# A change to a kernel

A Trainium2 kernel in Tile. Each change is traced through the code before it is run; then its result is given, and at the end why.

## The inputs

From the reference program:

~~~python
kernel_name = 'mk_flamingo_gated_d1_seqx_r2_ee6b0b'
~~~

The reference program's inputs, by name, type and shape:

~~~text
x: float32 [32, 100, 512]
ctx_1024: float32 [32, 722, 512]
mask_BxS2_bk1: bool [32, 722]
g_xattn: float32 [1]
g_ffn: float32 [1]
L0_xattn_W: float32 [512, 512]
L0_xattn_final_v: float32 [1, 512]
L0_ffn_clip_x: float32 [1]
L0_ffn_clip_down: float32 [1]
L0_ffn_w_gate: float32 [1408, 512]
L0_ffn_w_up: float32 [1408, 512]
L0_ffn_w_down: float32 [512, 1408]
~~~

## The kernel

This version passes the check below.

~~~python
import math
from contextlib import ExitStack
from functools import partial
from heapq import heapify, heappop, heappush
from itertools import cycle
from types import GeneratorType
import concourse.bass as bass
import concourse.tile as tile
from concourse import mybir
from concourse.masks import make_identity
from concourse._compat import with_exitstack
F32 = mybir.dt.float32
F32R = mybir.dt.float32r
BF16 = mybir.dt.bfloat16
I32 = mybir.dt.int32
U8 = mybir.dt.uint8
AF = mybir.ActivationFunctionType
ALU = mybir.AluOpType
AX = mybir.AxisListType
PSUM = bass.MemoryType.PSUM
P = 128
B, S, D = 32, 100, 512
S2 = 722
NL = 4
FF = 1408
NFC = D // P
NIC = FF // P
GB = 4
NG = B // GB
NP = B // 2
TB = GB * S
NT = B * S
NTT = NT // P
LN_EPS = 1e-5
QMAX = 127.0
MAGIC = 12582912.0
MASKED = -1e30
NO_SYNC = mybir.DependencyInfo(mybir.DependencyClass.NoSync, mybir.DependencyReason.DATA)
def _plan():
    order = [r for g in range(NG) for r in (g, B // 2 - 1 - g, B // 2 + g, B - 1 - g)]
    caps = []
    for r in order:
        u = (B - r) / (B + 1)
        c = S2 // 4 * (u + 0.75 * math.sqrt(u * (1.0 - u) / (B + 2))) + 1.0
        caps.append(min(S2 // 4, 2 * math.ceil(c / 2)))
    return order, caps
ORDER, CAPS = _plan()
NKG = [sum(CAPS[g * GB : (g + 1) * GB]) for g in range(NG)]
KMAX = max(CAPS)
NX = 16
def run_events(events):
    heap = list(events)
    heapify(heap)
    n = len(heap)
    while heap:
        time, _, fn = heappop(heap)
        gen = fn()
        if not isinstance(gen, GeneratorType):
            continue
        delay = next(gen, None)
        if delay is not None:
            heappush(heap, (time + delay, n, partial(resumed, gen)))
            n += 1
def resumed(gen):
    return gen
def finished(gen):
    while True:
        try:
            next(gen)
        except StopIteration as end:
            return end.value
def first_key(i):
    return sum(CAPS[i // GB * GB : i])
class Common:
    def __init__(self, nc, **kw):
        self.nc = nc
        self.__dict__.update(kw)
    def ln_stats(self, pool, src, mv, b):
        nc = self.nc
        st = pool.tile([S, nc.vector.BN_STATS_DIM], F32, tag="bnst", name=f"bnst{b}")
        nc.vector.bn_stats(st, src)
        nc.vector.bn_aggr(mv[:, b, :], st)
    def ln_rstd(self, mv, rstd, b0, n):
        nc, sl = self.nc, slice(b0, b0 + n)
        nc.gpsimd.tensor_scalar(rstd[:, sl], mv[:, sl, 1], LN_EPS, 1.0, ALU.add, ALU.mult)
        nc.gpsimd.tensor_tensor(rstd[:, sl], rstd[:, sl], self.nhalf[:, :n], ALU.pow)
    def ln_apply(self, dst, src, mv, rstd, b):
        self.nc.vector.tensor_scalar(dst, src, mv[:, b, 0:1], rstd[:, b : b + 1], ALU.subtract, ALU.mult)
    def weight_tile(self, pool, ps, src, row0, width, scale_col, dst, slots=None):
        nc = self.nc
        pieces = [(c, min(D, width - c)) for c in range(0, width, D)]
        name = f"{dst.name}_{row0}"
        ws, wqs, inv = {}, {}, {}
        def load(k):
            c, n = pieces[k]
            ws[k] = next(slots)[:, :n] if slots else pool.tile([P, n], F32, tag="wnat", bufs=4, name=f"wn_{name}_{c}")
            nc.sync.dma_start(out=ws[k], in_=src[row0 : row0 + P, c : c + n])
        def scale():
            big = pool.tile([P, len(pieces)], F32, tag="wbig", name=f"wb_{name}")
            for k in range(len(pieces)):
                nc.vector.tensor_reduce(big[:, k : k + 1], ws[k], AX.X, ALU.max, apply_absolute_value=True)
            if len(pieces) > 1:
                nc.vector.tensor_reduce(big[:, 0:1], big, AX.X, ALU.max)
            nc.vector.tensor_scalar_mul(scale_col, big[:, 0:1], 1.0 / QMAX)
            inv[0] = pool.tile([P, 1], F32, tag="winv", name=f"wi_{name}")
            nc.vector.reciprocal(inv[0], scale_col)
        def quantise(k):
            c, n = pieces[k]
            w = ws.pop(k)
            wqs[k] = pool.tile([P, n], BF16, tag="wq", bufs=4, name=f"wq_{name}_{c}")
            nc.gpsimd.tensor_scalar(w, w, inv[0], MAGIC, ALU.mult, ALU.add)
            nc.gpsimd.tensor_scalar(wqs[k], w, -MAGIC, 1.0, ALU.add, ALU.mult)
        def transpose(k):
            c0, m = pieces[k][0] // P, pieces[k][1] // P
            wq = wqs.pop(k)
            tp = ps.tile([P, m, P], BF16, tag="misc", name=f"wtp_{name}_{c0}")
            for c in range(m):
                nc.tensor.transpose(tp[:, c, :], wq[:, c * P : (c + 1) * P], self.identb)
            yield 0.3
            nc.scalar.copy(dst[:, c0 : c0 + m, row0 : row0 + P], tp)
        return load, scale, [(partial(quantise, k), partial(transpose, k)) for k in range(len(pieces))]
    def start(self, pool):
        self.xs = [t.rearrange("p (j c s) -> p j c s", j=GB, c=NFC) for t in
                   (self.raw_ctx[:, : GB * NFC * S], self.wT.rearrange("p c d -> p (c d)")[:, : GB * NFC * S])]
        tiles = [pool.tile([S, D], F32, name=f"x{n}") for n in range(NX)]
        self.xr = {i: tiles[i % NX] for i in range(B)}
        self.mv1 = pool.tile([S, B, 2], F32, name="mv1")
        self.rstd1 = pool.tile([S, B], F32, name="rstd1")
        self.mv2 = pool.tile([S, B, 2], F32, name="mv2")
        self.rstd2 = pool.tile([S, B], F32, name="rstd2")
    def load_batch(self, i):
        return self.nc.values_load_multi_w_load_instructions(
            self.perm[0:1, i : i + 1], engines=[mybir.EngineType.SP], min_val=0, max_val=B - 1,
            skip_runtime_bounds_check_because="a batch's index, by its rank")
    def batch(self, i):
        if i not in self.regs:
            self.regs[i] = self.load_batch(i)[1][0]
        return self.regs[i]
    def load_x(self, i):
        self.nc.sync.dma_start(out=self.xr[i], in_=self.x[bass.ds(self.batch(i), 1)].rearrange("o p d -> p (o d)"))
    def load_ctx(self, i):
        k0, n = first_key(i) * NFC, CAPS[i] * NFC
        self.nc.sync.dma_start(
            out=self.raw_ctx[:, k0 : k0 + n],
            in_=self.ctx_t[bass.ds(self.batch(i), 1), :, S2 * NFC - n :].rearrange("o p n -> p (o n)"))
    def load_xs(self, g):
        self.nc.sync.dma_start(
            out=self.xs[g % 2], in_=self.xn2_dram[g * GB : (g + 1) * GB].rearrange("j p (c s) -> p j c s", c=NFC))
    def out_scale(self, pool, ps):
        nc = self.nc
        sdp = ps.tile([P, D], F32, tag="misc", name="sdp")
        for c in range(NFC):
            dg = pool.tile([P, P], F32, tag="dg", name=f"dg{c}")
            nc.gpsimd.tensor_scalar(dg, self.ident, self.sd[:, c : c + 1], 1.0, ALU.mult, ALU.mult)
            nc.tensor.matmul(sdp[:, c * P : (c + 1) * P], self.ones, dg, start=True, stop=True)
            yield 0.5
        nc.vector.tensor_scalar_mul(self.oscale, sdp, self.tanh_f)
    def x2_prep(self, pool, ps, xn, i):
        nc = self.nc
        tp = ps.tile([P, NFC, S], F32, tag="misc", name=f"x2tp{i}")
        for c in range(NFC):
            nc.tensor.transpose(tp[:, c, :], xn[:, c * P : (c + 1) * P], self.ident[:S, :S])
        t = pool.tile([P, NFC * S], F32, tag="xs2", name=f"xs2_{i}")
        tp = tp.rearrange("p c s -> p (c s)")
        yield 0.4
        nc.scalar.copy(t, tp)
        nc.vector.tensor_reduce(self.amax[:, i : i + 1], tp, AX.X, ALU.max, apply_absolute_value=True)
        return lambda: nc.sync.dma_start(out=self.xn2_dram[i], in_=t)
    def weight_work(self):
        c = self
        work = [(c.w_gate, i * P, D, c.sg[:, i : i + 1], c.wgT) for i in range(NIC)]
        work += [(c.w_up, i * P, D, c.su[:, i : i + 1], c.wuT) for i in range(NIC)]
        work += [(c.w_down, i * P, FF, c.sd[:, i : i + 1], c.wdT) for i in range(NFC)]
        return work
def general_attention(tc, cm, apool):
    nc = tc.nc
    KC = (S2 + P - 1) // P
    KLAST = S2 - (KC - 1) * P
    NFULL = (KC - 1) * P
    HALVES = ((0, 362), (362, 360))
    with ExitStack() as es:
        p2 = es.enter_context(tc.tile_pool(name="gp2", bufs=2))
        ps_k = es.enter_context(tc.tile_pool(name="gps_k", bufs=2, space=PSUM))
        ps_1 = es.enter_context(tc.tile_pool(name="gps_1", bufs=1, space=PSUM))
        wT = cm.wT
        ctxT, vnat, msk, qT, kT, prob, pv, sums = ({} for _ in range(8))
        xr = cm.xr
        def load_x(g):
            for i in range(g * GB, (g + 1) * GB):
                cm.load_x(i)
        def load_ctx(b):
            v = cm.batch(b)
            c = p2.tile([P, S2 * NFC], F32, tag="ctxT", name=f"gctxT{b}")
            nc.sync.dma_start(out=c, in_=cm.ctx_t[bass.ds(v, 1)].rearrange("o p n -> p (o n)"))
            m = p2.tile([S, S2], U8, tag="mask", name=f"gmask{b}")
            nc.sync.dma_start(out=m, in_=cm.mask[bass.ds(v, 1), :].to_broadcast([S, S2]))
            t = p2.tile([P, KC, D], F32, tag="vnat", name=f"gvnat{b}")
            nc.sync.dma_start(out=t[:, : KC - 1, :],
                              in_=cm.ctx_nat[bass.ds(v, 1), :NFULL, :].rearrange("o (c p) d -> p (o c) d", p=P))
            nc.sync.dma_start(out=t[:KLAST, KC - 1, :],
                              in_=cm.ctx_nat[bass.ds(v, 1), NFULL:, :].rearrange("o p d -> p (o d)"))
            ctxT[b], msk[b], vnat[b] = c.rearrange("p (k c e) -> p k c e", c=NFC, e=2), m, t
        def ln1(g):
            for j in range(GB):
                cm.ln_stats(p2, xr[g * GB + j], cm.mv1, g * GB + j)
            cm.ln_rstd(cm.mv1, cm.rstd1, g * GB, GB)
        def ln2(g):
            cm.ln_rstd(cm.mv2, cm.rstd2, g * GB, GB)
            for j in range(GB):
                b = g * GB + j
                cm.ln_apply(xr[b], xr[b], cm.mv2, cm.rstd2, b)
                finished(cm.x2_prep(p2, ps_1, xr[b], b))()
        def q_pair(pr):
            xnT = p2.tile([P, NFC, 2 * S], F32, tag="xnT", name=f"gxnT{pr}", bufs=1)
            for j in range(2):
                b = 2 * pr + j
                xn = p2.tile([S, D], F32, tag="xn", name=f"gxn{b}")
                cm.ln_apply(xn, xr[b], cm.mv1, cm.rstd1, b)
                tp = ps_1.tile([P, NFC, S], F32, tag="misc", name=f"gxtp{b}")
                for c in range(NFC):
                    nc.tensor.transpose(tp[:, c, :], xn[:, c * P : (c + 1) * P], cm.ident[:S, :S])
                nc.scalar.copy(xnT[:, :, j * S : (j + 1) * S], tp)
            q = p2.tile([P, NL, 2 * S], F32, tag="qT", name=f"gqT{pr}")
            for lp in range(NL // 2):
                qp = ps_1.tile([P, 2, 2 * S], F32, tag="misc", name=f"gqp{pr}_{lp}")
                for k in range(2):
                    l = 2 * lp + k
                    for c in range(NFC):
                        nc.tensor.matmul(qp[:, k, :], wT[:, c, l * P : (l + 1) * P], xnT[:, c, :],
                                         start=(c == 0), stop=(c == NFC - 1))
                for k in range(2):
                    l = 2 * lp + k
                    nc.vector.tensor_scalar(q[:, l, :], qp[:, k, :], 0.0, cm.fv[:, l : l + 1], ALU.max, ALU.mult)
            qT[pr] = q
        def k_proj(b, l):
            k = p2.tile([P, S2], F32, tag="kT", name=f"gkT{b}_{l}", bufs=3)
            for k0, n in HALVES:
                kp = ps_k.tile([P, n], F32, tag="kp", name=f"gkp{b}_{l}_{k0}")
                for c in range(NFC):
                    nc.tensor.matmul(kp, wT[:, c, l * P : (l + 1) * P],
                                     ctxT[b][:, k0 // 2 : (k0 + n) // 2, c, :],
                                     start=(c == 0), stop=(c == NFC - 1))
                if k0 == 0:
                    nc.scalar.activation(k[:, :n], kp, AF.Relu)
                else:
                    nc.vector.tensor_scalar_max(k[:, k0:], kp, 0.0)
            kT[b, l] = k
        def scores(b, l):
            k, pr = kT.pop((b, l)), b // 2
            sp = ps_1.tile([S, 2, 512], F32, tag="sc", name=f"gsc{b}_{l}")
            e = p2.tile([S, S2], F32, tag="prob", name=f"gprob{b}_{l}", bufs=3)
            for a, (k0, n) in enumerate(HALVES):
                nc.tensor.matmul(sp[:, a, :n], qT[pr][:, l, (b % 2) * S : (b % 2 + 1) * S], k[:, k0 : k0 + n],
                                 start=True, stop=True)
            for a, (k0, n) in enumerate(HALVES):
                nc.vector.scalar_tensor_tensor(e[:, k0 : k0 + n], msk[b][:, k0 : k0 + n], MASKED, sp[:, a, :n],
                                               ALU.mult, ALU.add)
            nmax = p2.tile([S, 1], F32, tag="nmax", name=f"gnmax{b}_{l}")
            nc.vector.tensor_reduce(nmax, e, AX.X, ALU.max, negate=True)
            if l == 0:
                sums[b] = p2.tile([S, NL], F32, tag="sums", name=f"gsums{b}")
            nc.scalar.activation(e, e, AF.Exp, bias=nmax, accum_out=sums[b][:, l : l + 1])
            prob[b, l] = e
        def prob_t(b, l):
            e = prob.pop((b, l))
            tp = ps_1.tile([P, 2, 512], F32, tag="pT", name=f"gpT{b}_{l}")
            eT = p2.tile([P, KC, S], F32, tag="eT", name=f"geT{b}_{l}")
            for c in range(KC - 1):
                nc.tensor.transpose(tp[:, 0, c * S : (c + 1) * S], e[:, c * P : (c + 1) * P], cm.ident[:S, :S])
            nc.tensor.transpose(tp[:KLAST, 1, :S], e[:, (KC - 1) * P :], cm.ident[:S, :S])
            nc.vector.tensor_copy(eT[:, : KC - 1, :].rearrange("p c s -> p (c s)"), tp[:, 0, : (KC - 1) * S])
            nc.scalar.copy(eT[:KLAST, KC - 1, :], tp[:KLAST, 1, :S])
            return eT
        def attend(b, l, eT):
            if l == 0:
                pv[b] = ps_1.tile([S, D], F32, tag="pv", name=f"gpv{b}")
            cols = slice(l * P, (l + 1) * P)
            for c in range(KC):
                kc = P if c < KC - 1 else KLAST
                nc.tensor.matmul(pv[b][:, cols], eT[:kc, c, :], vnat[b][:kc, c, cols],
                                 start=(c == 0), stop=(c == KC - 1))
            if l == NL - 1:
                r = p2.tile([S, NL], F32, tag="r", name=f"gr{b}")
                nc.vector.reciprocal(r, sums.pop(b))
                nc.vector.tensor_scalar_mul(r, r, cm.tanh_x[:S])
                for ll in range(NL):
                    cols = slice(ll * P, (ll + 1) * P)
                    nc.vector.scalar_tensor_tensor(xr[b][:, cols], pv[b][:, cols], r[:, ll : ll + 1], xr[b][:, cols],
                                                   ALU.mult, ALU.add)
                nc.sync.dma_start(out=cm.x2_dram[b], in_=xr[b])
                cm.ln_stats(p2, xr[b], cm.mv2, b)
        weights = cm.weight_work()
        load_ctx(0)
        load_x(0)
        load_x(1)
        load_ctx(1)
        ln1(0)
        ln1(1)
        steps = [(b, l) for b in range(B) for l in range(NL)]
        n = len(steps)
        for i in range(n + 2):
            if i < n:
                b, l = steps[i]
                k_proj(b, l)
                if i == 0:
                    q_pair(0)
            eT = prob_t(*steps[i - 2]) if i >= 2 else None
            if 1 <= i <= n:
                scores(*steps[i - 1])
            if i >= 2:
                pb, pl = steps[i - 2]
                attend(pb, pl, eT)
                if pl == NL - 1:
                    if pb + 2 < B:
                        load_ctx(pb + 2)
                    if pb % GB == GB - 1:
                        g = pb // GB
                        ln2(g)
                        if g + 2 < NG:
                            load_x(g + 2)
                            ln1(g + 2)
            if i < n:
                if b % 2 == 1 and l == 1 and b // 2 + 1 < B // 2:
                    q_pair(b // 2 + 1)
                elif weights and b >= 2:
                    load, scale, parts = cm.weight_tile(p2, ps_1, *weights.pop(0))
                    for k in range(len(parts)):
                        load(k)
                    scale()
                    for quantise, transpose in parts:
                        quantise()
                        finished(transpose())
        assert not weights
        finished(cm.out_scale(p2, ps_1))
        cm.load_xs(0)
        cm.load_xs(1)
def short_attention(tc, cm, apool):
    nc = tc.nc
    with ExitStack() as es:
        p2 = es.enter_context(tc.tile_pool(name="w2", bufs=2))
        ps = es.enter_context(tc.tile_pool(name="wps", bufs=2, space=PSUM))
        nmask = p2.tile([B, KMAX], BF16, name="nmask", bufs=1)
        cH, cL, xn1, xT, qT, kT, val, prob, xn2, store, bias = ({} for _ in range(11))
        xr = cm.xr
        raw_ctx = cm.raw_ctx
        nb = apool.tile([S, B], F32, name="nb")
        wH = apool.tile([P, NFC, D], F32R, name="wH")
        wL = apool.tile([P, NFC, D], F32R, name="wL")
        def split_w(l):
            cols = slice(l * P, (l + 1) * P)
            nc.scalar.copy(wH[:, :, cols], cm.wT[:, :, cols])
            yield 0.6
            nc.vector.tensor_tensor(wL[:, :, cols], cm.wT[:, :, cols], wH[:, :, cols].bitcast(F32), ALU.subtract)
        def load_v(i):
            v, val[i] = cm.batch(i), []
            for c in range(chunks(i)):
                t = p2.tile([P, D], F32, tag="v", name=f"v{i}_{c}", bufs=11)
                k0 = S2 - (chunks(i) - c) * P
                nc.sync.dma_start(out=t, in_=cm.ctx_nat[bass.ds(v, 1), k0 : k0 + P, :].rearrange("o p d -> p (o d)"))
                val[i].append(t)
        def chunks(i):
            return (CAPS[i] + P - 1) // P
        def split_ctx(g, each=False):
            cH[g] = p2.tile([P, NFC, NKG[g]], F32R, tag="cH", name=f"cH{g}", bufs=1)
            cL[g] = p2.tile([P, NFC, NKG[g]], F32R, tag="cL", name=f"cL{g}", bufs=1)
            pieces = [(first_key(i), CAPS[i]) for i in range(g * GB, (g + 1) * GB)] if each else [(0, NKG[g])]
            for k0, n in pieces:
                r = raw_ctx[:, k0 * NFC : (k0 + n) * NFC].rearrange("p (k c e) -> p c k e", c=NFC, e=2)
                H, L = (t[g][:, :, k0 : k0 + n].rearrange("p c (k e) -> p c k e", e=2) for t in (cH, cL))
                nc.scalar.copy(H, r)
                yield 0.7 if each else 1.5
                nc.vector.tensor_tensor(L, r, H.bitcast(F32), ALU.subtract)
        def normalise(dst, src, i, rstd):
            nc.scalar.activation(dst, src, AF.Identity, bias=nb[:, i : i + 1], scale=rstd[:, i : i + 1])
        def stats(i, mv, rstd):
            cm.ln_stats(p2, xr[i], mv, i)
            yield 0.7
            cm.ln_rstd(mv, rstd, i, 1)
            nc.gpsimd.tensor_scalar(nb[:, i : i + 1], mv[:, i, 0:1], rstd[:, i : i + 1], -1.0, ALU.mult, ALU.mult)
        def warm_up(n):
            t = ps.tile([P, P], F32, tag="misc", name="warm")
            for _ in range(n):
                nc.tensor.matmul(t, cm.ones, cm.ident, start=True, stop=True)
        def ln1(i):
            return stats(i, cm.mv1, cm.rstd1)
        def x_apply(i):
            xn1[i] = p2.tile([S, D], F32, tag="xn2" if i in (2, 3) else "xn", name=f"xn{i}")
            normalise(xn1[i], xr[i], i, cm.rstd1)
        def x_prep(i):
            g, j = i // GB, i % GB
            if j == 0:
                xT[g] = tuple(p2.tile([P, NFC, TB], F32R, tag=f"xT{n}", name=f"xT{n}{g}", bufs=1) for n in "HL")
            xn = xn1.pop(i)
            tp = ps.tile([P, NFC, S], F32, tag="sc" if i in (2, 3) else "misc", name=f"xtp{i}")
            for c in range(NFC):
                nc.tensor.transpose(tp[:, c, :], xn[:, c * P : (c + 1) * P], cm.ident[:S, :S])
            H, L = (t[:, :, j * S : (j + 1) * S] for t in xT[g])
            yield 0.42
            nc.scalar.copy(H, tp)
            yield 0.42
            nc.vector.tensor_tensor(L, tp, H.bitcast(F32), ALU.subtract)
        def project(dst, l, H, L):
            cols = slice(l * P, (l + 1) * P)
            terms = [(w, t, c) for w, t in ((wH, H), (wL, H), (wH, L)) for c in range(NFC)]
            for n, (w, t, c) in enumerate(terms):
                nc.tensor.matmul(dst, w[:, c, cols], t[:, c, :], start=(n == 0), stop=(n == len(terms) - 1))
        def q_proj(g, l):
            if l == 0:
                qT[g] = p2.tile([P, NL, TB], F32, tag="qT", name=f"qT{g}")
            qp = ps.tile([P, TB], F32, tag="kp", name=f"qp{g}_{l}")
            project(qp, l, *xT[g])
            yield 2.1
            nc.vector.tensor_scalar(qT[g][:, l, :], qp, 0.0, cm.fv[:, l : l + 1], ALU.max, ALU.mult)
        def k_proj(g, l):
            if l == 0:
                kT[g] = p2.tile([P, NL, NKG[g]], F32, tag="kT", name=f"kT{g}")
            kp = ps.tile([P, NKG[g]], F32, tag="kp", name=f"kp{g}_{l}")
            project(kp, l, cH[g], cL[g])
            yield 2.1
            nc.scalar.activation(kT[g][:, l, :], kp, AF.Relu)
        units = [(i, h0, NL // chunks(i)) for i in range(B) for h0 in range(0, NL, NL // chunks(i))]
        of_group = [[n for n, u in enumerate(units) if u[0] // GB == g] for g in range(NG)]
        def scores(n):
            i, h0, nh = units[n]
            g, j, c = i // GB, i % GB, CAPS[i]
            w, k0 = chunks(i) * P, first_key(i)
            sp = ps.tile([S, nh, w], F32, tag="sc", name=f"sc{n}")
            nc.tensor.matmul(sp[:, :, :c], cm.pick[:, i : i + 1].to_broadcast([B, S]),
                             nmask[:, KMAX - c :].rearrange("b (o k) -> b o k", o=1).to_broadcast([B, nh, c]),
                             start=True, stop=False)
            for h in range(nh):
                nc.tensor.matmul(sp[:, h, :c], qT[g][:, h0 + h, j * S : (j + 1) * S], kT[g][:, h0 + h, k0 : k0 + c],
                                 start=False, stop=(h == nh - 1))
            e = p2.tile([S, nh, w], F32, tag="e", name=f"e{n}", bufs=3)
            if c < w:
                nc.gpsimd.memset(e[:, :, : w - c], 0.0)
            yield 0.88
            nmax = p2.tile([S, nh], F32, tag="nmax", name=f"nmax{n}")
            nc.vector.tensor_reduce(nmax, sp[:, :, :c], AX.X, ALU.max, negate=True)
            yield 0.42
            sums = p2.tile([S, nh], F32, tag="sums", name=f"sums{n}", bufs=3)
            for h in range(nh):
                nc.scalar.activation(e[:, h, w - c :], sp[:, h, :c], AF.Exp, bias=nmax[:, h : h + 1],
                                     accum_out=sums[:, h : h + 1])
            prob[n] = e, sums
        def prob_t(n):
            e, sums = prob[n]
            e = e.rearrange("s h k -> s (h k)")
            tp = ps.tile([P, 4, S], F32, tag="pT", name=f"pT{n}", bufs=1)
            for c in range(4):
                nc.tensor.transpose(tp[:, c, :], e[:, c * P : (c + 1) * P], cm.ident[:S, :S])
            eT = p2.tile([P, 4, S], F32, tag="eT", name=f"eT{n}")
            yield 0.35
            nc.scalar.copy(eT, tp)
            r = p2.tile([S, units[n][2], 1], F32, tag="r", name=f"r{n}")
            nc.vector.reciprocal(r[:, :, 0], sums)
            nc.vector.tensor_scalar_mul(r, r, cm.tanh_x[:S])
            prob[n] = eT, r
        def attend(n):
            i, h0, nh = units[n]
            eT, r = prob.pop(n)
            m = chunks(i)
            pv = ps.tile([S, nh, P], F32, tag="pv", name=f"pv{n}", bufs=1)
            for h in range(nh):
                cols = slice((h0 + h) * P, (h0 + h + 1) * P)
                for c in range(m):
                    nc.tensor.matmul(pv[:, h, :], eT[:, h * m + c, :], val[i][c][:, cols],
                                     start=(c == 0), stop=(c == m - 1))
            yield 0.88
            t = p2.tile([S, nh, P], F32, tag="av", name=f"av{n}")
            nc.vector.tensor_tensor(t, pv, r.to_broadcast([S, nh, P]), ALU.mult)
            yield 0.63
            xs = xr[i][:, h0 * P : (h0 + nh) * P]
            nc.gpsimd.tensor_tensor(xs, xs, t.rearrange("s h d -> s (h d)"), ALU.add)
        def ln2(i):
            return stats(i, cm.mv2, cm.rstd2)
        def x2_apply(i):
            xn2[i] = p2.tile([S, D], F32, tag="xn2", name=f"xn2_{i}")
            normalise(xn2[i], xr[i], i, cm.rstd2)
        def x2_prep(i):
            store[i] = yield from cm.x2_prep(p2, ps, xn2.pop(i), i)
        def store_x2(i):
            nc.sync.dma_start(out=cm.x2_dram[i], in_=xr[i])
        def store_xn2(i):
            store.pop(i)()
        ev = []
        def at(time, fn, *a):
            ev.append((time, len(ev), partial(fn, *a)))
        U = 3.5
        starts = [0.0] + [20.0 + 8 * U * g for g in range(NG)]
        nc.vector.tensor_scalar_mul(nmask, cm.mrow[:, S2 - KMAX :], MASKED)
        for g in range(NG):
            t0, t1 = starts[g], starts[g + 1]
            first = GB * g
            if g == 0:
                at(-9.0, warm_up, 10)
                for l in range(NL):
                    at((-8.0, -0.5, 1.0, 1.6)[l], split_w, l)
                at(-7.0, split_ctx, 0, True)
                for j in range(GB):
                    at(-9.0, cm.load_x, j)
                    at(-0.4 + 0.4 * j, ln1, j)
                    at(2.4 + 0.8 * j, x_apply, j)
                    at((3.9, 5.7, 5.8, 5.9)[j], x_prep, j)
                for l in range(NL):
                    at(2.0 * l, k_proj, 0, l)
                    at(7.9 + 2.0 * l, q_proj, 0, l)
            else:
                before = starts[g - 1]
                at(t0 + 0.2, split_ctx, g)
                for l in range(NL):
                    at(t0 + U * l, q_proj, g, l)
                    at(t0 + U * (l + 4), k_proj, g, l)
                for j in range(GB):
                    if g == 1:
                        at(6.0 + 2.0 * j, ln1, first + j)
                        at(13.0 + 1.2 * j, x_apply, first + j)
                        at(14.8 + 1.2 * j, x_prep, first + j)
                    else:
                        at(before + U * (1.0 + 1.0 * j), ln1, first + j)
                        at(before + U * (3.0 + 1.0 * j), x_apply, first + j)
                        at(before + U * (4.1 + 1.0 * j), x_prep, first + j)
            for j in range(GB):
                i = first + j
                if g > 0:
                    at(starts[g - 1] + (-6.0 if g == 1 else U * (-3.5 + j)), cm.load_x, i)
                    at(starts[g - 1] + (0.5 + j if g == 1 else U * (2.0 + 0.3 * j)), cm.load_ctx, i)
                at(t0 + (12.0 + j if g == 0 else U * (3.5 + 1.3 * j)), load_v, i)
            nu = len(of_group[g])
            step = 8 * U / nu if g + 1 < NG else 3.0
            for k, n in enumerate(of_group[g]):
                i = units[n][0]
                t = t1 + 0.3 + step * k
                at(t, scores, n)
                at(t + 4.5, prob_t, n)
                at(t + 8.0, attend, n)
                if k + 1 == nu or units[of_group[g][k + 1]][0] != i:
                    late = 0.0 if g + 1 == NG else 1.0
                    at(t + 10.5 + late, ln2, i)
                    at(t + 13.0 + 2 * late, x2_apply, i)
                    at(t + 15.0 + 4 * late, x2_prep, i)
                    at(t + 12.0 + 2 * late, store_x2, i)
                    at(t + 17.0 + 5 * late, store_xn2, i)
        work = cm.weight_work()
        slots = cycle([cm.wT[:, c, :] for c in range(NFC)])
        t, dt = 4.0, (starts[NG] - 12.0) / sum((w[2] + D - 1) // D for w in work)
        for w in work:
            load, scale, steps = cm.weight_tile(p2, ps, *w, slots=slots)
            for k in range(len(steps)):
                at(t + k * dt, load, k)
            last = t + (len(steps) - 1) * dt
            at(last + 4.0, scale)
            for k, (quantise, transpose) in enumerate(steps):
                at(last + 5.5 + k * dt, quantise)
                at(last + 10.0 + k * dt, transpose)
            t += len(steps) * dt
        at(t + 14.0, cm.out_scale, p2, ps)
        at(starts[NG] + 14.0, cm.load_xs, 0)
        at(starts[NG] + 15.0, cm.load_xs, 1)
        with tc.manual_schedule():
            run_events(ev)
def ffn(tc, cm, es_w):
    with ExitStack() as ctx:
        _ffn(ctx, tc, cm, es_w)
def _ffn(ctx, tc, cm, es_w):
    nc = tc.nc
    ident, ones, nmagic, pmagic, amax = cm.ident, cm.ones, cm.nmagic, cm.pmagic, cm.amax
    sg, su, wgT, wuT, wdT = cm.sg, cm.su, cm.wgT, cm.wuT, cm.wdT
    hpool = ctx.enter_context(tc.tile_pool(name="h", bufs=1))
    h = hpool.tile([P, NIC, NT], F32, name="h")
    hmax = cm.hmax
    def global_scale(ps, parts, sig, k):
        mx, gm, sc, inv = (cm.small[:, 4 * k + j : 4 * k + j + 1] for j in range(4))
        nc.vector.tensor_reduce(mx, parts, AX.X, ALU.max)
        nc.vector.tensor_scalar_mul(cm.diag, ident, mx)
        every = ps.tile([P, P], F32, name=f"every{k}", tag="gs", bufs=1)
        nc.tensor.matmul(every, ones, cm.diag, start=True, stop=True)
        nc.vector.tensor_reduce(gm, every, AX.X, ALU.max)
        nc.vector.tensor_scalar(sc, gm, sig, 1.0 / QMAX, ALU.mult, ALU.mult)
        nc.vector.reciprocal(inv, sc)
        return sc, inv
    def quantise(q, t, inv, on_act, last):
        if on_act:
            nc.scalar.activation(t, t, AF.Identity, bias=pmagic, scale=inv)
        else:
            nc.vector.tensor_scalar(t, t, inv, MAGIC, ALU.mult, ALU.add)
        nc.vector.tensor_scalar(t, t, MAGIC + QMAX, MAGIC - QMAX - 1.0, ALU.min, ALU.max)
        if last is nc.scalar:
            nc.scalar.activation(q, t, AF.Identity, bias=nmagic)
        else:
            last.tensor_scalar(q, t, -MAGIC, 1.0, ALU.add, ALU.mult)
    with tc.tile_pool(name="ffn", bufs=2) as fp, tc.tile_pool(name="ps_f", bufs=3, space=PSUM) as ps_f:
        xq = {}
        def quantise_x(g, parts):
            xq[g] = fp.tile([P, GB, NFC, S], BF16, name=f"xq{g}", tag="xq")
            n = NFC // parts
            for c in range(0, NFC, n):
                quantise(xq[g][:, :, c : c + n, :], cm.xs[g % 2][:, :, c : c + n, :], sx_inv,
                         parts == 1 or c > 0, nc.vector if parts > 1 else nc.gpsimd)
        sx, sx_inv = global_scale(ps_f, amax, cm.sig_x, 0)
        sgx = fp.tile([P, NIC], F32, name="sgx", bufs=1)
        sux = fp.tile([P, NIC], F32, name="sux", bufs=1)
        quantise_x(0, NFC)
        nc.vector.tensor_scalar_mul(sgx, sg, sx)
        nc.vector.tensor_scalar_mul(sux, su, sx)
        for g in range(NG):
            for i in range(NIC):
                gp = ps_f.tile([P, TB], F32, name=f"gp{g}_{i}", tag="gp")
                up = ps_f.tile([P, TB], F32, name=f"up{g}_{i}", tag="up")
                for dst, w in ((gp, wgT), (up, wuT)):
                    for c in range(NFC):
                        nc.tensor.matmul(dst, w[:, c, i * P : (i + 1) * P], xq[g][:, :, c, :],
                                         start=(c == 0), stop=(c == NFC - 1))
                hs = h[:, i, g * TB : (g + 1) * TB]
                sl = fp.tile([P, TB], F32, name=f"sl{g}_{i}", tag="sl")
                nc.scalar.activation(sl, gp, AF.Silu, scale=sgx[:, i : i + 1])
                nc.vector.scalar_tensor_tensor(hs, up, sux[:, i : i + 1], sl, ALU.mult, ALU.mult)
                nc.vector.tensor_reduce(hmax[:, g * NIC + i : g * NIC + i + 1], hs, AX.X, ALU.max,
                                        apply_absolute_value=True)
                if i == 2 and g + 1 < NG:
                    quantise_x(g + 1, 1)
                if i == 4 and g + 2 < NG:
                    cm.load_xs(g + 2)
    es_w.close()
    with tc.tile_pool(name="o", bufs=4) as op, tc.tile_pool(name="ps_o", bufs=4, space=PSUM) as ps_o:
        sh, sh_inv = global_scale(ps_o, hmax, cm.sig_d, 1)
        oscale = cm.oscale
        x2 = {}
        def load2(t):
            x2[t] = op.tile([P, D], F32, name=f"x2_{t}", tag="x2")
            nc.sync.dma_start(out=x2[t], in_=cm.x2_dram.rearrange("b s d -> (b s) d")[t * P : (t + 1) * P, :])
        for t in range(3):
            load2(t)
        stored, reg = [], {}
        for t in range(NTT):
            hs = h[:, :, t * P : (t + 1) * P]
            hq = op.tile([P, NIC, P], BF16, name=f"hq{t}", tag="hq", bufs=3)
            if t == 0:
                for i in range(0, NIC, 3):
                    n = min(3, NIC - i)
                    quantise(hq[:, i : i + n, :], hs[:, i : i + n, :], sh_inv, i > 0, nc.vector)
                nc.gpsimd.tensor_scalar(oscale, oscale, sh, 1.0, ALU.mult, ALU.mult)
            else:
                quantise(hq, hs, sh_inv, t % 2 == 1, nc.scalar)
            if t + 3 < NTT:
                load2(t + 3)
            o = ps_o.tile([P, D], F32, name=f"o{t}", tag="o", bufs=3)
            for i in range(NIC):
                nc.tensor.matmul(o, hq[:, i, :], wdT[:, i, :], start=(i == 0), stop=(i == NIC - 1))
            os = op.tile([P, D], F32, name=f"os{t}", tag="os")
            nc.vector.tensor_tensor(os, o, oscale, ALU.mult)
            nc.gpsimd.tensor_tensor(os, os, x2.pop(t), ALU.add)
            for i in range(t * P // S, ((t + 1) * P - 1) // S + 1):
                if i not in reg:
                    loads, (reg[i],) = cm.load_batch(i)
                    if len(stored) > 4:
                        tc.add_manual_dep(loads[0].ins, stored[-4].name, NO_SYNC, reason="registers are few")
                r0, r1 = max(i * S, t * P), min((i + 1) * S, (t + 1) * P)
                d = nc.sync.dma_start(
                    out=cm.out[bass.ds(reg[i], 1), r0 - i * S : r1 - i * S, :].rearrange("o s d -> s (o d)"),
                    in_=os[r0 - t * P : r1 - t * P, :])
                tc.declare_no_dep(d.ins, group="out", reason="the places of different batches differ")
                tc.add_to_no_dep_group("out", d.ins)
                stored.append(d.ins)
@with_exitstack
def gated_xattn_ffn(ctx: ExitStack, tc: tile.TileContext, x, ctx_nat, ctx_t, mask, plan, g_xattn, g_ffn,
                    w_t, final_v, clip_x, clip_down, w_gate, w_up, w_down, out):
    nc = tc.nc
    const = ctx.enter_context(tc.tile_pool(name="const", bufs=1))
    dram = ctx.enter_context(tc.tile_pool(name="dram", bufs=1, space=bass.MemoryType.DRAM))
    x2_dram = dram.tile([B, S, D], F32, name="x2d", tag="x2d")
    xn2_dram = dram.tile([B, P, NFC * S], F32, name="xn2d", tag="xn2d")
    ident = const.tile([P, P], F32, name="ident")
    identb = const.tile([P, P], BF16, name="identb")
    ones = const.tile([P, P], F32, name="ones")
    nmagic = const.tile([P, 1], F32, name="nmagic")
    pmagic = const.tile([P, 1], F32, name="pmagic")
    nhalf = const.tile([S, GB], F32, name="nhalf")
    amax = const.tile([P, B], F32, name="amax")
    raw = const.tile([P, 4], F32, name="raw")
    act = const.tile([P, 4], F32, name="act")
    tanh_x, tanh_f, sig_x, sig_d = (act[:, j : j + 1] for j in range(4))
    fv = const.tile([P, NL], F32, name="fv")
    sg = const.tile([P, NIC], F32, name="sg")
    su = const.tile([P, NIC], F32, name="su")
    sd = const.tile([P, NFC], F32, name="sd")
    wdT = const.tile([P, NIC, D], BF16, name="wdT")
    wT = const.tile([P, NFC, D], F32, name="wT")
    flag = const.tile([1, 1], I32, name="flag")
    perm = const.tile([1, B], I32, name="perm")
    hmax = const.tile([P, NG * NIC], F32, name="hmax")
    small = const.tile([P, 8], F32, name="small")
    diag = const.tile([P, P], F32, name="diag")
    oscale = const.tile([P, D], F32, name="oscale")
    mrow = const.tile([B, S2], U8, name="mrow")
    pick = const.tile([B, B], BF16, name="pick")
    raw_ctx = const.tile([P, max(NKG) * NFC], F32, name="raw_ctx")
    cm = Common(nc, regs={}, perm=perm, raw_ctx=raw_ctx, ident=ident, identb=identb, ones=ones, nhalf=nhalf, nmagic=nmagic,
                pmagic=pmagic, amax=amax, tanh_x=tanh_x, tanh_f=tanh_f, sig_x=sig_x, sig_d=sig_d, fv=fv, sg=sg, su=su,
                sd=sd, hmax=hmax, small=small, diag=diag, oscale=oscale, wdT=wdT, wT=wT, mrow=mrow, pick=pick, x=x, ctx_nat=ctx_nat, ctx_t=ctx_t, mask=mask,
                w_gate=w_gate, w_up=w_up, w_down=w_down, x2_dram=x2_dram, xn2_dram=xn2_dram, out=out)
    with tc.tile_pool(name="start", bufs=1) as start, tc.tile_pool(name="ps_0", bufs=1, space=PSUM) as ps_0, \
            tc.manual_schedule():
        pl = start.tile([B, 2 * B + 2], F32, name="plan")
        back = start.tile([B, S2], F32, name="back")
        nc.sync.dma_start(out=mrow, in_=mask)
        nc.scalar.dma_start(out=pl, in_=plan)
        for j, src in enumerate((g_xattn, g_ffn, clip_x, clip_down)):
            nc.sync.dma_start(out=raw[:, j : j + 1], in_=src.rearrange("(o n) -> o n", o=1).to_broadcast([P, 1]))
        for l in range(NL):
            nc.scalar.dma_start(out=wT[:, :, l * P : (l + 1) * P],
                                in_=w_t[:, l * P : (l + 1) * P].rearrange("(c p) h -> p c h", p=P))
        nc.sync.dma_start(out=fv, in_=final_v)
        nc.gpsimd.iota(back, [[-1, S2]], base=S2, channel_multiplier=0, allow_small_or_imprecise_dtypes=True)
        make_identity(nc, ident)
        nc.gpsimd.memset(nmagic, -MAGIC)
        nc.gpsimd.memset(pmagic, MAGIC)
        nc.gpsimd.memset(nhalf, -0.5)
        nc.vector.memset(ones, 1.0)
        nc.scalar.activation(act, ones[:, :4], AF.Sigmoid)
        place, caps, index, tie = pl[:, :B], pl[0:1, B : 2 * B], pl[:, 2 * B : 2 * B + 1], pl[:, 2 * B + 1 :]
        keys = start.tile([B, 1], F32, name="keys")
        skey = start.tile([B, 1], F32, name="skey")
        rank = start.tile([B, 1], F32, name="rank")
        sel = start.tile([B, B], F32, name="sel")
        fits = start.tile([1, B], F32, name="fits")
        nc.vector.scalar_tensor_tensor(back, mrow, 0.0, back, ALU.is_equal, ALU.mult)
        nc.vector.tensor_reduce(keys, back, AX.X, ALU.max)
        nc.vector.tensor_scalar(skey, keys, float(B), tie, ALU.mult, ALU.add)
        nc.vector.tensor_scalar_mul(sel, ident[:B, :B], skey)
        krow = ps_0.tile([B, B], F32, name="krow")
        nc.tensor.matmul(krow, ones[:B, :B], sel, start=True, stop=True)
        nc.vector.tensor_scalar(sel, krow, skey, None, ALU.is_gt)
        nc.vector.tensor_reduce(rank, sel, AX.X, ALU.add)
        nc.vector.tensor_scalar(sel, place, rank, None, ALU.is_equal)
        row = ps_0.tile([1, 2, B], F32, name="row")
        nc.tensor.matmul(row[:, 0, :], index, sel, start=True, stop=True)
        nc.tensor.matmul(row[:, 1, :], keys, sel, start=True, stop=True)
        nc.vector.tensor_copy(perm, row[:, 0, :])
        nc.vector.tensor_tensor(fits, row[:, 1, :], caps, ALU.is_le)
        nc.vector.scalar_tensor_tensor(fits, row[:, 1, :], 1.0, fits, ALU.is_ge, ALU.mult)
        nc.vector.tensor_reduce(flag, fits, AX.X, ALU.min)
        nc.vector.tensor_copy(pick, sel)
        nc.vector.tensor_copy(identb, ident)
        nc.scalar.activation(act[:, 2:4], raw[:, 2:4], AF.Sigmoid)
        nc.scalar.activation(act[:, 0:2], raw[:, 0:2], AF.Tanh)
        for i in range(GB):
            cm.load_ctx(i)
    ok = nc.values_load(flag[0:1, 0:1], min_val=0, max_val=1,
                        skip_runtime_bounds_check_because="the least of zeros and ones")
    with tc.If(ok == 1, preferred_fallthrough_block=True) as cond:
        both(tc, cm, short_attention)
    with cond.Else():
        both(tc, cm, general_attention)
def both(tc, cm, attention):
    regs, cm.regs = cm.regs, dict(cm.regs)
    es_w = ExitStack()
    wgu = es_w.enter_context(tc.tile_pool(name="wgu", bufs=1, side="right"))
    cm.wgT = wgu.tile([P, NFC, FF], BF16, name="wgT")
    cm.wuT = wgu.tile([P, NFC, FF], BF16, name="wuT")
    with tc.tile_pool(name="att", bufs=1, side="right") as apool:
        cm.start(apool)
        attention(tc, cm, apool)
    ffn(tc, cm, es_w)
    cm.regs = regs
def kernel(**inputs):
    import numpy as np
    import concourse.bacc as bacc
    from concourse.bass_utils import run_bass_kernel_spmd
    a = {k: np.asarray(v) for k, v in inputs.items()}
    arrays = {
        "x": a["x"],
        "ctx_nat": a["ctx_1024"],
        "ctx_t": a["ctx_1024"].reshape(B, S2 // 2, 2, NFC, P).transpose(0, 4, 1, 3, 2).reshape(B, P, S2 * NFC),
        "mask": a["mask_BxS2_bk1"],
        "plan": np.stack([np.array(ORDER + CAPS + [b, B - 1 - b], np.float32) for b in range(B)]),
        "g_xattn": a["g_xattn"],
        "g_ffn": a["g_ffn"],
        "w_t": a["L0_xattn_W"].T,
        "final_v": a["L0_xattn_final_v"].reshape(NL, P).T,
        "clip_x": a["L0_ffn_clip_x"],
        "clip_down": a["L0_ffn_clip_down"],
        "w_gate": a["L0_ffn_w_gate"],
        "w_up": a["L0_ffn_w_up"],
        "w_down": a["L0_ffn_w_down"],
    }
    nc = bacc.Bacc("TRN2", target_bir_lowering=False, num_devices=1)
    feeds, args = {}, []
    for name, v in arrays.items():
        v = np.ascontiguousarray(v)
        feeds[f"in_{name}_dram"] = v
        args.append(nc.dram_tensor(f"in_{name}_dram", v.shape, mybir.dt.from_np(v.dtype), kind="ExternalInput").ap())
    args.append(nc.dram_tensor("out_0_dram", (B, S, D), F32, kind="ExternalOutput").ap())
    with tile.TileContext(nc) as tc:
        gated_xattn_ffn(tc, *args)
    r = run_bass_kernel_spmd(nc, [feeds], core_ids=[0])
    return r.results[0]["out_0_dram"].reshape(B, S, D)
~~~

## The check

Each version is built for the chip and then run in the instruction-level simulator with its race detector on. The run must end, and the outputs must be finite and agree with the reference within bounds. A version can fail by a data race, a semaphore race, a deadlock, NaN or inf, wrong values, a read of memory that it has not written, or a refusal by the build. The simulator fills memory that was never written with NaN and refuses most reads of bytes that still belong to an earlier tile. Tile gives a tile its slot at its first write; tiles of one tag take their slots in the order in which the code first writes them, while other ready work may be reordered; a deadlock over slots is found when the kernel is built.

## Change 1, to the kernel above

~~~diff
--- before.py
+++ after.py
@@ -155,7 +155,7 @@
             nc.tensor.matmul(sdp[:, c * P : (c + 1) * P], self.ones, dg, start=True, stop=True)
             yield 0.5
         nc.vector.tensor_scalar_mul(self.oscale, sdp, self.tanh_f)
-    def x2_prep(self, pool, ps, xn, i):
+    def x2_prep(self, pool, ps, xn, i, largest=True):
         nc = self.nc
         tp = ps.tile([P, NFC, S], F32, tag="misc", name=f"x2tp{i}")
         for c in range(NFC):
@@ -164,7 +164,8 @@
         tp = tp.rearrange("p c s -> p (c s)")
         yield 0.4
         nc.scalar.copy(t, tp)
-        nc.vector.tensor_reduce(self.amax[:, i : i + 1], tp, AX.X, ALU.max, apply_absolute_value=True)
+        if largest:
+            nc.vector.tensor_reduce(self.amax[:, i : i + 1], tp, AX.X, ALU.max, apply_absolute_value=True)
         return lambda: nc.sync.dma_start(out=self.xn2_dram[i], in_=t)
     def weight_work(self):
         c = self
@@ -418,7 +419,8 @@
             project(kp, l, cH[g], cL[g])
             yield 2.1
             nc.scalar.activation(kT[g][:, l, :], kp, AF.Relu)
-        units = [(i, h0, NL // chunks(i)) for i in range(B) for h0 in range(0, NL, NL // chunks(i))]
+        units = [(i, h0, NL // chunks(i)) for i in range(B - GB) for h0 in range(0, NL, NL // chunks(i))]
+        units += [(i, h0, NL // 2) for h0 in (0, NL // 2) for i in range(B - GB, B)]
         of_group = [[n for n, u in enumerate(units) if u[0] // GB == g] for g in range(NG)]
         def scores(n):
             i, h0, nh = units[n]
@@ -447,11 +449,12 @@
             e, sums = prob[n]
             e = e.rearrange("s h k -> s (h k)")
             tp = ps.tile([P, 4, S], F32, tag="pT", name=f"pT{n}", bufs=1)
-            for c in range(4):
+            m = units[n][2] * chunks(units[n][0])
+            for c in range(m):
                 nc.tensor.transpose(tp[:, c, :], e[:, c * P : (c + 1) * P], cm.ident[:S, :S])
             eT = p2.tile([P, 4, S], F32, tag="eT", name=f"eT{n}")
             yield 0.35
-            nc.scalar.copy(eT, tp)
+            nc.scalar.copy(eT[:, :m, :], tp[:, :m, :])
             r = p2.tile([S, units[n][2], 1], F32, tag="r", name=f"r{n}")
             nc.vector.reciprocal(r[:, :, 0], sums)
             nc.vector.tensor_scalar_mul(r, r, cm.tanh_x[:S])
@@ -467,6 +470,11 @@
                     nc.tensor.matmul(pv[:, h, :], eT[:, h * m + c, :], val[i][c][:, cols],
                                      start=(c == 0), stop=(c == m - 1))
             yield 0.88
+            if i >= B - GB:
+                for h in range(nh):
+                    xs = xr[i][:, (h0 + h) * P : (h0 + h + 1) * P]
+                    nc.vector.scalar_tensor_tensor(xs, pv[:, h, :], r[:, h, :], xs, ALU.mult, ALU.add)
+                return
             t = p2.tile([S, nh, P], F32, tag="av", name=f"av{n}")
             nc.vector.tensor_tensor(t, pv, r.to_broadcast([S, nh, P]), ALU.mult)
             yield 0.63
@@ -476,9 +484,13 @@
             return stats(i, cm.mv2, cm.rstd2)
         def x2_apply(i):
             xn2[i] = p2.tile([S, D], F32, tag="xn2", name=f"xn2_{i}")
-            normalise(xn2[i], xr[i], i, cm.rstd2)
+            if i < B - GB:
+                normalise(xn2[i], xr[i], i, cm.rstd2)
+            else:
+                cm.ln_apply(xn2[i], xr[i], cm.mv2, cm.rstd2, i)
+                nc.vector.tensor_reduce(cm.amax[:S, i : i + 1], xn2[i], AX.X, ALU.max, apply_absolute_value=True)
         def x2_prep(i):
-            store[i] = yield from cm.x2_prep(p2, ps, xn2.pop(i), i)
+            store[i] = yield from cm.x2_prep(p2, ps, xn2.pop(i), i, i < B - GB)
         def store_x2(i):
             nc.sync.dma_start(out=cm.x2_dram[i], in_=xr[i])
         def store_xn2(i):
@@ -486,11 +498,12 @@
         ev = []
         def at(time, fn, *a):
             ev.append((time, len(ev), partial(fn, *a)))
-        U = 3.5
-        starts = [0.0] + [20.0 + 8 * U * g for g in range(NG)]
+        starts = [0.0, 18.5] + [18.5 + 26.0 * g for g in range(1, NG - 1)] + [18.5 + 26.0 * (NG - 2) + 38.0]
         nc.vector.tensor_scalar_mul(nmask, cm.mrow[:, S2 - KMAX :], MASKED)
+        nc.gpsimd.memset(cm.amax[:, B - GB :], 0.0)
         for g in range(NG):
             t0, t1 = starts[g], starts[g + 1]
+            U = (t1 - t0) / 8
             first = GB * g
             if g == 0:
                 at(-9.0, warm_up, 10)
@@ -506,35 +519,35 @@
                     at(2.0 * l, k_proj, 0, l)
                     at(7.9 + 2.0 * l, q_proj, 0, l)
             else:
-                before = starts[g - 1]
-                at(t0 + 0.2, split_ctx, g)
+                before, V = starts[g - 1], (t0 - starts[g - 1]) / 8
+                at(before + (V * 4.1 if g > 1 else 9.0), split_ctx, g)
                 for l in range(NL):
-                    at(t0 + U * l, q_proj, g, l)
-                    at(t0 + U * (l + 4), k_proj, g, l)
+                    last = g + 1 == NG
+                    at(t0 + U * (2 * (l // 2) + l if last else l), k_proj, g, l)
+                    at(t0 + U * (2 * (l // 2) + l + 2 if last else l + 4), q_proj, g, l)
                 for j in range(GB):
-                    if g == 1:
-                        at(6.0 + 2.0 * j, ln1, first + j)
-                        at(13.0 + 1.2 * j, x_apply, first + j)
-                        at(14.8 + 1.2 * j, x_prep, first + j)
-                    else:
-                        at(before + U * (1.0 + 1.0 * j), ln1, first + j)
-                        at(before + U * (3.0 + 1.0 * j), x_apply, first + j)
-                        at(before + U * (4.1 + 1.0 * j), x_prep, first + j)
+                    at(before + V * (3.5 + 0.9 * j), ln1, first + j)
+                    at(t0 + U * (-0.5 + 0.45 * j if last else -1.3 + 0.9 * j), x_apply, first + j)
+                    at(t0 + U * (0.2 + 0.9 * j) * (0.5 if last else 1.0), x_prep, first + j)
             for j in range(GB):
                 i = first + j
                 if g > 0:
-                    at(starts[g - 1] + (-6.0 if g == 1 else U * (-3.5 + j)), cm.load_x, i)
-                    at(starts[g - 1] + (0.5 + j if g == 1 else U * (2.0 + 0.3 * j)), cm.load_ctx, i)
-                at(t0 + (12.0 + j if g == 0 else U * (3.5 + 1.3 * j)), load_v, i)
-            nu = len(of_group[g])
-            step = 8 * U / nu if g + 1 < NG else 3.0
+                    at(starts[g - 1] + (-6.0 if g == 1 else V * (-3.5 + j)), cm.load_x, i)
+                    at(starts[g - 1] + (0.5 + j if g == 1 else V * (0.5 + 0.3 * j)), cm.load_ctx, i)
+                at(t0 + (12.0 + j if g == 0 else U * (3.5 + (0.4 if last else 1.3) * j)), load_v, i)
+            nu, nu6 = len(of_group[g]), len(of_group[NG - 2])
             for k, n in enumerate(of_group[g]):
                 i = units[n][0]
-                t = t1 + 0.3 + step * k
+                if g + 2 < NG:
+                    t = t1 + 0.3 + 26.0 / nu * k
+                elif g + 1 < NG:
+                    t = t1 + 0.3 + 3.6 * k
+                else:
+                    t = t1 + 2.6 * (k - 4) if k >= 4 else t0 + 0.3 + 3.6 * (k + nu6)
                 at(t, scores, n)
                 at(t + 4.5, prob_t, n)
                 at(t + 8.0, attend, n)
-                if k + 1 == nu or units[of_group[g][k + 1]][0] != i:
+                if i not in (units[m][0] for m in of_group[g][k + 1 :]):
                     late = 0.0 if g + 1 == NG else 1.0
                     at(t + 10.5 + late, ln2, i)
                     at(t + 13.0 + 2 * late, x2_apply, i)
~~~

### Trace

1. The hunks in order.
 - `x2_prep` gets `largest=True`, which guards the reduce from PSUM `tp` into `amax`.
 - `units`: group 7 (i = 28..31) becomes eight units of two heads, half by half.
 - `prob_t`: `m` transposes, and a copy of `[:, :m, :]` (tags pT, eT).
 - `attend`: for i >= 28, `scalar_tensor_tensor` from `pv` into `xr`.
 - `x2_apply`: for i >= 28, `ln_apply` plus a reduce into `amax[:S, i]`; `x2_prep` passes the flag.
 - New `starts`, a per-group `U`, and a memset of `amax[:, 28:]`.
 - New times for `split_ctx`, k before q, ln1, `x_apply`, `x_prep`, loads and units (tags cH, cL, xT, xn, kp, kT, qT, v, misc; `raw_ctx`).

2. Constants. `starts` has 2 + 6 + 1 = 9 entries: 0, 18.5, 44.5, 70.5, 96.5, 122.5, 148.5, 174.5, 212.5. U is 2.3125 for group 0, 3.25 for groups 1 to 6 and 4.75 for group 7. Rank 7 gives cap 148, rank 8 gives 144, rank 23 gives 62, rank 24 gives 56. Chunks in group 7 are 2,2,1,1. Groups 0..4 have 5 units and 5 v tiles (rank 11 has cap 128, one chunk). Groups 5 and 6 have 6 and 6.

3. Is the smaller unit consistent? For i = 30, nh = 2 and w = 128, so `e` is [S,256] flat and m = 2*1 = 2 transposes cover it. `attend` reads `eT[:, h*1+0]`, slices 0 and 1, both copied. For i = 28, m = 4 and slices 0..3 are read. Earlier groups have nh*chunks = 4. The unwritten part of `eT` is never read. `sp` for i = 28 is 2*256 fp32, one bank.

4. New operands. `scalar_tensor_tensor(xs, pv[:, h, :], r[:, h, :], xs, ...)` on VectorE has one PSUM tensor, one SBUF tensor and an [S,1] scalar. The PSUM page allows at most one PSUM tensor input, and this has one. All start at partition 0. Each head writes its own 128 columns once. The early `return` ends the generator, and `next(gen, None)` takes that.

5. Does `amax` stay complete? The memset zeroes [:, 28:32] on all partitions before the schedule. Each `x2_apply` then writes rows 0..99 with the row maximum over D of `xn2`. `global_scale` takes the maximum over all columns and partitions, so token-wise or feature-wise partials give the same global value. Rows 100..127 hold 0, not NaN. Groups 0..6 still write the feature-wise column. The general path keeps the default `largest=True`.

6. cH/cL (one buffer). `split_ctx(g)` sits at before + 4.1V. The last `k_proj(g-1, 3)` emits its matmuls at before + 3V, so all readers precede the new first write. For g = 1: the split is at 9.0, the last k_proj at 6.0. `raw_ctx`: loads for g at before + 0.5V..1.4V come after the split of g-1, 4.1V into the preceding period, and before the split of g. For g = 1, loads are at 0.5..3.5, while split 0 ends near -4.2. Closed.

7. xT (one buffer). `x_prep` j = 0 is at t0 + 0.2U; `q_proj(g-1,3)` is at before + 7U. Group 7: 174.975 against 171.25. Before `q_proj(g,0)`: the middle last prep ends at 9.43 + 0.84 = 10.27, q at 13. Group 7: 6.89 + 0.84 = 7.73 against 9.5. Group 1: prep at 19.15, q_proj(0,3) at 13.9. Closed.

8. xn (two buffers). apply(j+2) is at 0.5U + 0.9Uj, prep(j) at 0.2U + 0.9Uj. Group 7: 0.4 against 0.1. ln1 at before + 3.5V + 0.9Vj precedes apply: group 1, 8.1 (+0.7) against 14.3; j = 3, 14.3 against 23.1. Closed.

9. kT, qT, kp. Last scores of a 5-unit group end at 0.3 + 20.8 + 1.3 = 22.4 < 26, before kT[g+2] starts. q_proj 3 ends at 22.75 + 2.1 = 24.85, before 26.3. Group 7: k for heads 0,1 at 0, 4.75; q at 9.5, 14.25; the first scores at 0.3 + 3.6*6 = 21.9. Heads 2,3: q at 28.5, 33.25 (+2.1), scores from 38. kp is held 2.1 at spacing 3.25 or more. Closed.

10. v (11 buffers). Groups 4 and 5 total 5 + 6 = 11 even if nothing was released. Groups 5 and 6: at 148.5 + 11.4 there are 6 + 2; i = 20 is released at 12.6, so at 15.6 there are 4 + 4 and at 19.8 there are 9; never above 9. Group 7 loads from 16.6, when group 6 holds 4. Closed.

11. Other tags at steps 3.6 and 2.6: e lives 4.5 (two of three), eT 3.15 (two of two), r 4.03 (two of two, the third at 5.2). pT is held 0.35 and pv 0.88. xn2 in group 6 is held 4.0: i = 25 is applied at 26.1 and transposed at 30.1, i = 27 is applied at 33.3. Closed.

12. misc (two PSUM buffers) needs care. dt = 200.5/34 = 5.897. Weight transposes fall at 14 + 5.897n; n = 19 gives 126.044, its copy 126.344. `x_prep(21)` is at 122.5 + 3.575 = 126.075. `x2_prep(13)` is at 107.2 + 19 = 126.2. So a third misc tile is first written in text order before the copy that frees the first. Is that a cycle? TensorE would wait for the scalar copy of the weight tile. That copy needs only transposes already ahead on TensorE. No scheduled ScalarE work between 126.2 and 126.344 depends on x2tp: k_proj's Relu is at 127.85, scores at 128.0, x2tp's own copy at 126.6. The engine order therefore has no cycle. Whether manual scheduling accepts a release traced later on another engine is not printed; this is the residual risk. Other x/x2 overlaps (48.1, 74.1, 100.1, 152.1) have no weight transpose inside. out_scale holds one tile over 218.5..220.5, with one weight tile at 220.4: two.

13. wT slots and xr. A weight piece is quantised by 2dt + 5.5 = 17.3 after its load, its slot reused at 4dt = 23.6. `split_w` ends at 2.2 before 4.0. Last quantise at 215.9, `load_xs(1)` at 227.5. xr: load_x(16) at 59.1, i = 0 last read at 39; load_x(19) at 68.9, i = 3 last read at 54.6. Live batch registers on SP peak near ten, around times 10 to 12, as the old times also gave. Closed.

14. Tail of group 7. For k >= 4: scores 212.5 + 2.6(k-4), attend writes `xr` at +8.88, ln2 at +10.5, rstd at +11.2, store at +12, `x2_apply` at +13, prep at +15. `i not in (...)` picks k = 4..7, so both halves precede. `last` and `V` are only evaluated for g > 0.

15. Weighing. No missing producer, illegal operand or value change was found. The riskiest new access is the third misc tile at 126.2, closed by `nc.scalar.copy(dst[...], tp)`, which depends on nothing behind it on TensorE. The forecast is a pass, with slot deadlock as the alternative.

Verdict before the run: it passes the check (chance of passing: 82 in 100).

### Result

The version passed the check.

## Why change 1 passed

A near version deadlocked:

~~~text
DeadlockException: Deadlock detected!
Tile r36_3937 (needed by I-3938, InstReciprocal from kernel.py::459) is waiting for a slot of tag 'r' of pool 'w2' (bufs=2); all of that tag's slots are held by r35_3851, r37_3886.
Tile pv37_3945 (needed by I-3946, InstMatmult from kernel.py::470) is waiting for a slot of tag 'pv' of pool 'wps' (bufs=1); all of that tag's slots are held by pv35_3903.
If the tiles on a line above must be live at the same time, raise bufs= for their tag or give some of them another tag.
  line 807, in kernel: with tile.TileContext(nc) as tc:
~~~

From that version to this one:

~~~diff
--- before.py
+++ after.py
@@ -528,5 +528,5 @@
                 for j in range(GB):
                     at(before + V * (3.5 + 0.9 * j), ln1, first + j)
-                    at(t0 + U * (-1.6 + 0.8 * j), x_apply, first + j)
+                    at(t0 + U * (-0.5 + 0.45 * j if last else -1.3 + 0.9 * j), x_apply, first + j)
                     at(t0 + U * (0.2 + 0.9 * j) * (0.5 if last else 1.0), x_prep, first + j)
             for j in range(GB):
@@ -536,5 +536,5 @@
                     at(starts[g - 1] + (0.5 + j if g == 1 else V * (0.5 + 0.3 * j)), cm.load_ctx, i)
                 at(t0 + (12.0 + j if g == 0 else U * (3.5 + (0.4 if last else 1.3) * j)), load_v, i)
-            nu = len(of_group[g])
+            nu, nu6 = len(of_group[g]), len(of_group[NG - 2])
             for k, n in enumerate(of_group[g]):
                 i = units[n][0]
@@ -542,7 +542,7 @@
                     t = t1 + 0.3 + 26.0 / nu * k
                 elif g + 1 < NG:
-                    t = t1 + 0.3 + 3.8 * k
+                    t = t1 + 0.3 + 3.6 * k
                 else:
-                    t = t1 + (2.6 * (k - 4) if k >= 4 else 4.2 * k - 20.0)
+                    t = t1 + 2.6 * (k - 4) if k >= 4 else t0 + 0.3 + 3.6 * (k + nu6)
                 at(t, scores, n)
                 at(t + 4.5, prob_t, n)
~~~

The place that broke in the near version is tag `r` (two buffers) where group 6 meets group 7.

In this version group 7 continues group 6's grid through `t0 + 0.3 + 3.6 * (k + nu6)`. Unit 35 starts at 189.2, unit 36 at 192.8 and unit 37 at 196.4. The `r` tiles are written at 194.05, 197.65 and 201.25, and the multiply in `attend` frees `r35` at 198.08, so two slots suffice.

The near version used `3.8 * k` and `4.2 * k - 20.0`. It also had other `x_apply` times, but the message names no tile of theirs. Unit 35 started at 190.0, unit 37 at 192.5 and unit 36 at 193.8, so group 7 started before group 6 had finished. `r35` came at 194.85, `r37` at 197.35 and `r36` at 198.65, while `r35`'s last reader came only at 198.88. The reciprocal for `r36` therefore stood ahead of that multiply on VectorE and waited for the slot the multiply would free. The message names exactly `r36` waiting on `r35` and `r37`. `pv37` waits on `pv35`, which the same blocked multiply frees. The slot rule comes from the message; the order on VectorE is the one in which the kernel wrote its instructions, which `tc.manual_schedule()` fixes here.

On a chip. No chip run of this version is shown, and a pass in the simulator leaves that open.

The trace in hindsight. The forecast was right. Step 11 decided it: `r` is held 4.03 and the third comes at 5.2 when units are 2.6 apart. It did not write out the seam, where 192.8 to 196.4 and 207.2 to 212.5 are wider still.

One clause of step 9 is false: `kp` tiles do not always start 3.25 or more apart. In group 0 the `k_proj` and `q_proj` events are 1.9 to 2.0 apart, less than the 2.1 for which a tile is held. Two buffers still suffice, because the third tile comes 3.9 or more after the first, so the step's conclusion stands.

The pass settles step 12's doubt: the third `misc` tile, first written at 126.2 before the copy at 126.344, is accepted. Step 15 ranked that place first and did not name the `r` seam, where the near run failed. In this version the seam has room: `r35` is freed at 198.08 and `r37` comes at 201.25. Step 13's peak of about ten registers rests on an estimate, and the register limit is not printed.

To carry over. When event times of two groups are retuned under a manual schedule, merge the units of both groups at their seam in time order, and check for each tag that the (bufs+1)-th first write comes after the first tile's last reader, or that this reader neither stands behind that write on an in-order engine nor waits, directly or through other engines, for anything that does; look above all where both sit on one in-order engine.
